# A change to a kernel

A Trainium2 kernel in raw Bass. Each change is traced through the code before it is run; then its result is given, and at the end why.

## The kernel

This version passes the check below. Parts that the changes do not touch are left out, as marked.

~~~python
from contextlib import ExitStack
import concourse.bass as bass
from concourse import mybir
F32 = mybir.dt.float32
F16 = mybir.dt.float16
ALU = mybir.AluOpType
ACT = mybir.ActivationFunctionType
AX = mybir.AxisListType
RMAX = bass.bass_isa.ReduceOp.max
P = 128
LN_EPS = 1e-5
DEG_EPS = 1e-8
# ... lines 13 to 16 left out
def wait(engine, semaphore, count):
    if not (isinstance(count, int) and count <= 0):
        engine.wait_ge(semaphore, count)
def build(nc, x, adj, adjT, wqk, bm, wlT, wgT, wv, woT, gate, sigma, out):
    B, C, N = x.shape
    O = adj.shape[0]
    D = wlT.shape[0]
    PAIRS = B // 2
    CC, OC, NC, DC = C // P, O // P, N // P, D // P
# ... lines 26 to 28 left out
    with ExitStack() as ctx:
        def sb(name, shape, dt=F32):
            return ctx.enter_context(nc.sbuf_tensor(name, [P, *shape], dt))
        def sem(name):
            return ctx.enter_context(nc.semaphore(name))
# ... lines 34 to 36 left out
        neg16 = sb("neg16", [P], F16)
        mask = sb("mask", [OC, O])
        exponent = sb("exponent", [4])
        shift = sb("shift", [1])
        bias_m = sb("bias_m", [OC])
# ... lines 42 to 49 stand in the diff
        scale = sb("scale", [8])
# ... lines 51 to 54 left out
        tiny = sb("tiny", [8])
        eps = sb("eps", [4])
        turn_q, turn_y, turn_o = sb("turn_q", [2]), sb("turn_y", [1]), sb("turn_o", [1])
# ... lines 58 to 66 stand in the diff
        a_row, b_row = sb("a_row", [2, N]), sb("b_row", [2, N])
        vb = sb("vb", [2, N])
        att = sb("att", [2, N])
        att_hi, att_lo = sb("att_hi", [2, NC, N], F16), sb("att_lo", [2, NC, N], F16)
        den_inv = sb("den_inv", [8])
# ... lines 72 to 91 left out
        wl_raw = agg_t[:].rearrange("p j c n -> p (j c n)").rearrange("p (c n) -> p c n", c=DC)
        wg_raw, wv_raw, wo_raw = y[:], o[:], h[:]
        adjT_raw = att[:].rearrange("p a n -> p (a n)")[:, 0:CC * O].rearrange("p (c n) -> p c n", c=CC)
        bank = [ctx.enter_context(nc.psum_tensor(f"bank{i}", [P, 512], F32)) for i in range(8)]
        halves = [b[:].rearrange("p (c n) -> p c n", c=2) for b in bank]
        late = (6, 7, 4, 5)
        names = """x_loaded xr_loaded small_loaded wl_loaded wg_loaded wv_loaded wo_loaded mask_loaded stored
# ... lines 99 to 105 stand in the diff
            exp_done v_mm v_hi_done v_lo_done r_mm mr_done al_done dl_done sl_done ag_done dgr_done sg_done
            kl_done k_done kt_mm kt_hi_done kt_lo_done o_mm o_done o_stat_done o_mv_done o_var_done o_rstd_done
# ... lines 108 to 119 left out
        def _(sp):
            sp.dma_start(adjT_raw, adjT.rearrange("(c p) o -> p c o", p=P)).then_inc(s["small_loaded"], 16)
            sp.dma_start(qk_raw[:], wqk).then_inc(s["small_loaded"], 16)
            sp.dma_start(bias_m[:], bm).then_inc(s["small_loaded"], 16)
            sp.dma_start(knobs[:, 0:1], gate).then_inc(s["small_loaded"], 16)
            sp.dma_start(knobs[:, 1:2], sigma).then_inc(s["small_loaded"], 16)
            def step(p, l1, l0, new):
                q, r = p + 1, p + 2
                if l0:
                    wait(sp, s["y_done"], 4 * q)
                    wait(sp, s["x_loaded"], 16 * (q + 1))
                    sp.dma_start(x_res[:], x_in[:]).then_inc(s["xr_loaded"], 16)
                if new:
                    wait(sp, s["x_lo_done"], 2 * r)
# ... lines 134 to 144 stand in the diff
                        sp.dma_start(out_v[p, j], o[:, 2 * j:2 * j + 2, :]).then_inc(s["stored"], 16)
            pipeline(sp, step)
            sp.wait_ge(s["stored"], 32 * PAIRS)
        @block.tensor
        def _(pe):
            def product(dst, parts, skip=False, first=True):
                n = len(parts)
                for i, (ah, al, bh, bl) in enumerate(parts):
                    pe.matmul(dst, ah, bh, start=(i == 0 and first), stop=False, skip_group_check=skip)
                    pe.matmul(dst, ah, bl, start=False, stop=False, skip_group_check=skip)
                    last = pe.matmul(dst, al, bh, start=False, stop=(i == n - 1), skip_group_check=skip)
                return last
# ... lines 157 to 165 stand in the diff
                q, r = p + 1, p + 2
# ... lines 167 to 173 stand in the diff
                        pe.matmul(bank[b][:], ones16[:], dk_lo[:, n, :].rearrange("p a n -> p (a n)"),
# ... lines 175 to 180 stand in the diff
                        e = slice((g % 4) * P, (g % 4 + 1) * P)
# ... lines 182 to 188 stand in the diff
                        product(bank[g % 4][:], [(hi[:, d, e], lo[:, d, e], ht_hi[:, d, :], ht_lo[:, d, :])
                                                 for d in range(DC)]).then_inc(s["z_mm"], 1)
                        if g == 1 and l0:
                            k_rows()
                    for k in range(4):
                        kind, j = k // 2, k % 2
# ... lines 195 to 203 stand in the diff
                            rows = slice(j * O + c * P, j * O + (c + 1) * P)
                            cols = slice(j * O, (j + 1) * O)
                            last = product(halves[4 + k][:, c, :],
                                           [(z_hi[:, 4 * kind + e, rows], z_lo[:, 4 * kind + e, rows],
# ... lines 208 to 213 stand in the diff
                                                        wvo_hi[:, d, :], wvo_lo[:, d, :]) for d in range(DC)])
# ... lines 215 to 228 left out
                    pe.wait_ge(s["v_lo_done"], 4 * p + 1)
# ... lines 230 to 243 stand in the diff
                            wait(pe, s["mr_done"], 2 * p + 2)
                        else:
                            pe.wait_ge(s["agg_done"], 8 * q + k - 3)
                        product(bank[b][:, 0:O + 1], [(att_hi[:, j, n, m], att_lo[:, j, n, m],
                                                       xw_hi[:, j, n, 0:O + 1], xw_lo[:, j, n, 0:O + 1])
                                                      for n in range(NC)]).then_inc(s["ot_mm"], 1)
# ... lines 250 to 257 left out
                if l0:
                    pe.wait_ge(s["agg_done"], 8 * q + 8)
# ... lines 260 to 264 left out
                if l1:
                    for k in range(4):
                        j, c = k // 2, slice((k % 2) * P, (k % 2 + 1) * P)
# ... lines 268 to 270 left out
                        product(bank[late[k]][:], [(kt_hi[:, j, m, c], kt_lo[:, j, m, c],
# ... lines 272 to 311 stand in the diff
        @block.scalar
# ... lines 313 to 330 stand in the diff
                    j, n = g // NC, g % NC
                    act.wait_ge(s["ab_done"], 2 * q + j + 1)
                    act.wait_ge(s["uv_done"], q + 1)
                    wait(act, s["att_done"], 8 * q + g - 1)
                    act.activation(vb[:, g % 2, :], b_row[:, j, :], ACT.Copy, scale=v_col[:, j, n:n + 1])\
                       .then_inc(s["vb_done"], 1)
                def att_hi_tile(g):
                    wait(act, s["ot_mm"], 8 * q)
# ... lines 339 to 341 left out
                def ab_rows():
                    for j in range(2):
                        act.wait_ge(s["t_done"], 2 * q + j + 1)
# ... lines 345 to 347 left out
                for g in range(8 + 3):
                    if l1 and g < 8:
                        act.wait_ge(s["z_mm"], 8 * p + g + 1)
                        act.activation(z_hi[:, g, :], bank[g % 4][:], ACT.Copy).then_inc(s["z_hi_done"], 1)
# ... lines 352 to 357 left out
                if l1:
                    for k in range(4):
                        act.wait_ge(s["v_mm"], 4 * p + k + 1)
                        act.activation(v_hi[:, k, :], bank[k][:], ACT.Copy).then_inc(s["v_hi_done"], 1)
                    for j in range(2):
                        act.wait_ge(s["clamp_done"], 2 * p + j + 1)
                        act.activation(a_g[:, j], a_g[:, j], ACT.Exp, scale=c_grav[:, 0:1]).then_inc(s["exp_done"], 1)
                if l0:
                    for k in range(8):
# ... lines 367 to 372 stand in the diff
                        act.activation(kt_hi[:, j], halves[4 + j], ACT.Copy).then_inc(s["kt_hi_done"], 1)
                if l0:
                    wait(act, s["h_done"], 4 * q)
                    for k in range(4):
                        act.wait_ge(s["to_mm"], 4 * q + k + 1)
# ... lines 378 to 386 stand in the diff
                if l0:
                    for d in range(DC):
                        act.wait_ge(s["ht_mm"], 4 * q + d + 1)
                        act.activation(ht_hi[:, d, :], bank[d][:], ACT.Copy).then_inc(s["ht_hi_done"], 1)
                if new:
                    act.wait_ge(s["q_rel_done"], r + 1)
                    wait(act, s["att_done"], 8 * r)
                    wait(act, s["vb_done"], 8 * r)
                    act.activation(u_col[:], q_rel[:], ACT.Exp, scale=c_u[:, 0:1])
                    act.activation(v_col[:], q_rel[:], ACT.Exp, scale=c_v[:, 0:1]).then_inc(s["uv_done"], 1)
# ... lines 397 to 401 left out
        def _(dve):
            def scales(cols, ready, done, count):
                lo, hi = cols
                dve.wait_ge(ready, 1)
                dve.tensor_scalar(unscale[:, lo:hi], top_all[:, lo:hi], 1e-30, 1.0 / TOP, ALU.max, ALU.mult)\
                   .then_inc(s["setup_a"], 1)
                dve.wait_ge(s["setup_a"], count)
                dve.reciprocal(scale[:, lo:hi], unscale[:, lo:hi]).then_inc(done, 1)
            def setup0():
# ... lines 411 to 415 left out
                dve.memset(xw_hi[:, :, :, O:OW], 1.0).then_inc(s["consts_set"], 1)
                dve.memset(xw_lo[:, :, :, O:OW], 0.0).then_inc(s["consts_set"], 1)
                dve.memset(shift[:], LN256).then_inc(s["consts_set"], 1)
                dve.wait_ge(s["small_loaded"], 80)
                dve.tensor_reduce(top_part[:, 0:1], adjT_raw, AX.XY, ALU.max, apply_absolute_value=True)
                dve.tensor_reduce(top_part[:, 1:2], qk_raw[:], AX.XY, ALU.max, apply_absolute_value=True)\
                   .then_inc(s["top0"], 1)
                dve.wait_ge(s["consts_set"], 7)
# ... lines 424 to 467 stand in the diff
                dve.scalar_tensor_tensor(out=c_grav[:], in0=unscale[:, 3:4], scalar=unscale[:, 3:4],
                                         in1=tiny[:, 1:2], op0=ALU.mult, op1=ALU.mult)
                dve.scalar_tensor_tensor(out=tiny[:, 6:7], in0=scale[:, 2:3], scalar=NORM_EPS2,
                                         in1=scale[:, 2:3], op0=ALU.mult, op1=ALU.mult).then_inc(s["setup_d"], 1)
# ... lines 472 to 495 stand in the diff
                        dve.tensor_scalar(a_row[:, j, :], bank[b][:], q_max[:, j:j + 1], 0.0, ALU.add, ALU.min)
                        dve.tensor_scalar(b_row[:, j, :], bank[b][:], q_max[:, j:j + 1], 0.0, ALU.add, ALU.max)\
                           .then_inc(s["t_done"], 1)
                def att_tile(g):
                    j, n = g // NC, g % NC
                    dve.wait_ge(s["vb_done"], 8 * q + g + 1)
                    wait(dve, s["att_lo_done"], 8 * q + g - 1)
# ... lines 503 to 505 left out
                for g in range(8 + 2):
                    if l1 and g < 8:
                        dve.wait_ge(s["z_hi_done"], 8 * p + g + 1)
                        dve.tensor_tensor(z_lo[:, g, :], bank[g % 4][:], z_hi[:, g, :], ALU.subtract)\
                           .then_inc(s["z_lo_done"], 1)
                    if l0 and g == 1:
                        t_rows()
                    if l0 and g >= 2:
# ... lines 514 to 520 stand in the diff
                    for k in range(4):
                        j, c = k // 2, k % 2
                        dve.wait_ge(s["s_mm"], 4 * p + j + 1)
                        block_ = halves[4 + j][:, c, c * P:(c + 1) * P]
# ... lines 525 to 540 left out
                    dve.scalar_tensor_tensor(out=sq_glo[:], in0=sq_g[:], scalar=2.0 ** -15, in1=sq_ghi[:],
                                             op0=ALU.mult, op1=ALU.subtract).then_inc(s["sq_glo_done"], 1)
# ... lines 543 to 567 left out
                    for j in range(2):
                        dve.wait_ge(s["r_mm"], p + 1)
# ... lines 570 to 586 stand in the diff
                        last = dve.scalar_tensor_tensor(out=a_g[:, j, c, :], in0=a_g[:, j, c, :], scalar=1.0,
# ... lines 588 to 594 stand in the diff
                    dve.tensor_scalar(deg_g2[:], deg_g[:], DEG_EPS, None, ALU.max).then_inc(s["dgr_done"], 1)
# ... lines 596 to 598 left out
                    dve.reciprocal(deg_g3[:], deg_g2[:]).then_inc(s["dgr_done"], 1)
                    dve.wait_ge(s["dl_done"], 3 * p + 2)
                    dve.reciprocal(deg_l4[:], deg_l3[:]).then_inc(s["dl_done"], 1)
                    dve.wait_ge(s["dgr_done"], 2 * p + 2)
                    dve.tensor_scalar(s_g[:], deg_g3[:], c_wg[:, 0:1], None, ALU.mult).then_inc(s["sg_done"], 1)
# ... lines 604 to 610 stand in the diff
                        dve.tensor_scalar(a_l[:, j, c, :], a_l[:, j, c, :], s_l[:, k:k + 1], None, ALU.mult)\
                           .then_inc(s["kl_done"], 1)
                    dve.wait_ge(s["sg_done"], p + 1)
                    for k in range(4):
                        j, c = k // 2, k % 2
                        dve.wait_ge(s["kl_done"], 4 * p + k + 1)
                        last = dve.scalar_tensor_tensor(out=a_l[:, j, c, :], in0=a_g[:, j, c, :],
                                                        scalar=s_g[:, k:k + 1], in1=a_l[:, j, c, :],
# ... lines 619 to 633 stand in the diff
                        dve.bn_stats(y_stat[:, k, :], y[:, k, :]).then_inc(s["y_stat_done"], 1)
# ... lines 635 to 642 left out
                    wait(dve, s["y_rstd_done"], q)
# ... lines 644 to 648 left out
                if l1:
                    wait(dve, s["stored"], 32 * p)
                    for k in range(4):
                        dve.wait_ge(s["o_mm"], 4 * p + k + 1)
                        dve.scalar_tensor_tensor(out=o[:, k, :], in0=bank[late[k]][:], scalar=c_out[:, 0:1],
                                                 in1=h[:, k, :], op0=ALU.mult, op1=ALU.add).then_inc(s["o_done"], 1)
                if l0:
                    dve.wait_ge(s["y_rstd_done"], q + 1)
                    dve.wait_ge(s["y_mv_done"], q + 1)
                    wait(dve, s["o_done"], 4 * q)
# ... lines 659 to 681 stand in the diff
                    for n in range(2 * NC):
                        last = dve.tensor_scalar(dk_lo[:, n, :], ident16[:], k_lo[:, n:n + 1], None, ALU.mult)
                    last.then_inc(s["dk_done"], 1)
# ... lines 685 to 692 stand in the diff
                        dve.wait_ge(s["o_done"], 4 * p + k + 1)
# ... lines 694 to 709 left out
        def _(pool):
            pool.memset(ident[:], 0.0).then_inc(s["setup_p"], 1)
            pool.memset(exponent[:], -0.5).then_inc(s["setup_p"], 1)
            pool.memset(top_part[:, 5:8], 0.0).then_inc(s["setup_p"], 1)
# ... lines 714 to 717 left out
            def largest(cols, ready, done):
# ... lines 719 to 730 stand in the diff
                    wait(pool, s["ot_mm"], 8 * q)
                    for g in range(8):
                        pool.wait_ge(s["att_hi_done"], 8 * q + g + 1)
                        n = (g // NC, g % NC)
                        pool.tensor_tensor(att_lo[:, n[0], n[1], :], att[:, g % 2, :], att_hi[:, n[0], n[1], :],
                                           ALU.subtract).then_inc(s["att_lo_done"], 1)
                if l1:
                    pool.wait_ge(s["sq_lc_done"], p + 1)
# ... lines 739 to 745 stand in the diff
                            .then_inc(s["x_lo_done"], 1)
                if l0:
# ... lines 748 to 750 left out
# ... lines 751 to 761 stand in the diff
                    pool.wait_ge(s["o_var_done"], p + 1)
                    wait(pool, s["normed"], 2 * p)
                    pool.tensor_tensor(o_rstd[:], o_var[:], exponent[:], ALU.pow).then_inc(s["o_rstd_done"], 1)
            largest((0, 2), s["top0"], s["top0_all"])
# ... lines 766 to 795 left out
~~~

## The check

Each version is built for the chip and then run in the instruction-level simulator with its race detector on. The run must end, and the outputs must be finite and agree with the reference within bounds. A version can fail by a data race, a semaphore race, a deadlock, NaN or inf, wrong values, a read of memory that it has not written, or a refusal by the build. The simulator fills memory that was never written with NaN and refuses most reads of bytes that still belong to an earlier tile.

## Change 1, to the kernel above

~~~diff
--- before.py
+++ after.py
@@ -42,8 +42,8 @@
         wl_hi, wl_lo = sb("wl_hi", [DC, D], F16), sb("wl_lo", [DC, D], F16)
         wg_hi, wg_lo = sb("wg_hi", [DC, D], F16), sb("wg_lo", [DC, D], F16)
         wvo_hi, wvo_lo = sb("wvo_hi", [DC, D], F16), sb("wvo_lo", [DC, D], F16)
-        wm_hi, wm_lo = sb("wm_hi", [CC, O], F16), sb("wm_lo", [CC, O], F16)
-        wqk_hi, wqk_lo = sb("wqk_hi", [CC, 2], F16), sb("wqk_lo", [CC, 2], F16)
+        OW = O + 2
+        wm_hi, wm_lo = sb("wm_hi", [CC, OW], F16), sb("wm_lo", [CC, OW], F16)
         qk_raw = sb("qk_raw", [CC, 2])
         knobs = sb("knobs", [2])
         top_part, top_all = sb("top_part", [8]), sb("top_all", [8])
@@ -58,9 +58,10 @@
         x_in = sb("x_in", [2, CC, N])
         x_res = sb("x_res", [2, CC, N])
         x_hi, x_lo = sb("x_hi", [2, CC, N], F16), sb("x_lo", [2, CC, N], F16)
-        OW = O + 2
         xw_hi, xw_lo = sb("xw_hi", [2, NC, OW], F16), sb("xw_lo", [2, NC, OW], F16)
+        qk = sb("qk", [2 * NC, 2])
         q_part, q_max, q_rel = sb("q_part", [2]), sb("q_max", [2]), sb("q_rel", [2, NC])
+        q_cols = qk[:, :, 0].rearrange("p (j n) -> p j n", j=2)
         k_hi, k_lo = sb("k_hi", [2 * NC], F16), sb("k_lo", [2 * NC], F16)
         dk_hi, dk_lo = sb("dk_hi", [2 * NC, P], F16), sb("dk_lo", [2 * NC, P], F16)
         u_col, v_col = sb("u_col", [2, NC]), sb("v_col", [2, NC])
@@ -99,7 +100,7 @@
             consts_set mask_cut top0 top0_all top1 top1_all topv topv_all scales0 scales1 scalev setup_a
             setup_d setup_p wm_hi_done wqk_hi_done wl_hi_done wvo_hi_done wm_lo_done wqk_lo_done wl_lo_done
             wvo_lo_done wvo_mm sig_a sig_d
-            x_hi_done x_lo_done wx_mm xw_hi_done xw_lo_done qk_mm k_mm k_hi_done k_lo_done dk_done q_part_done q_max_done q_rel_done uv_done
+            x_hi_done x_lo_done wx_mm xw_hi_done xw_lo_done k_mm k_hi_done k_lo_done dk_done q_part_done q_max_done q_rel_done uv_done
             t_done ab_done vb_done att_done att_hi_done att_lo_done ot_mm den_done agg_done to_mm relu_done
             y_done y_stat_done y_mv_done y_var_done y_rstd_done h_done ht_mm ht_hi_done ht_lo_done
             z_mm z_hi_done z_lo_done s_mm sq_l_done sq_lc_done r_l_done sq_g_done sq_ghi_done sq_glo_done diag_g_done diag_r_done g_mm clamp_done
@@ -134,11 +135,11 @@
                     wait(sp, s["xr_loaded"], 16 * r)
                     sp.dma_start(x_in[:], x_v[r]).then_inc(s["x_loaded"], 16)
                 if isinstance(p, int) and p == -2:
-                    sp.dma_start(mask[:], adj.rearrange("(c p) m -> p c m", p=P)).then_inc(s["mask_loaded"], 16)
+                    sp.dma_start(wl_raw, wlT.rearrange("(c p) e -> p c e", p=P)).then_inc(s["wl_loaded"], 16)
+                    sp.dma_start(wg_raw, wgT.rearrange("(c p) e -> p c e", p=P)).then_inc(s["wg_loaded"], 16)
                     sp.dma_start(wv_raw, wv.rearrange("(c p) d -> p c d", p=P)).then_inc(s["wv_loaded"], 16)
                     sp.dma_start(wo_raw, woT.rearrange("(c p) e -> p c e", p=P)).then_inc(s["wo_loaded"], 16)
-                    sp.dma_start(wl_raw, wlT.rearrange("(c p) e -> p c e", p=P)).then_inc(s["wl_loaded"], 16)
-                    sp.dma_start(wg_raw, wgT.rearrange("(c p) e -> p c e", p=P)).then_inc(s["wg_loaded"], 16)
+                    sp.dma_start(mask[:], adj.rearrange("(c p) m -> p c m", p=P)).then_inc(s["mask_loaded"], 16)
                 if l1:
                     for j in range(2):
                         sp.wait_ge(s["normed"], 2 * p + j + 1)
@@ -157,9 +158,10 @@
             def fuse_weights():
                 pe.wait_ge(s["wv_loaded"], 16)
                 pe.wait_ge(s["wo_loaded"], 16)
+                pe.wait_ge(s["t_done"], 2)
                 for d in range(DC):
                     for f in range(DC):
-                        last = pe.matmul(bank[d][:], wv_raw[:, f, d * P:(d + 1) * P], wo_raw[:, f, :],
+                        last = pe.matmul(bank[late[d]][:], wv_raw[:, f, d * P:(d + 1) * P], wo_raw[:, f, :],
                                          start=(f == 0), stop=(f == DC - 1))
                     last.then_inc(s["wvo_mm"], 1)
             def step(p, l1, l0, new):
@@ -167,7 +169,7 @@
                 def k_rows():
                     pe.wait_ge(s["dk_done"], q + 1)
                     for j, b in ((0, 7), (1, 4)):
-                        pe.wait_ge(s["xw_lo_done"], 4 * q + 2 + j)
+                        pe.wait_ge(s["xw_lo_done"], 8 * q + 8)
                         n = slice(j * NC, (j + 1) * NC)
                         pe.matmul(bank[b][:], ones16[:], dk_hi[:, n, :].rearrange("p a n -> p (a n)"),
                                   start=True, stop=False)
@@ -175,6 +177,7 @@
                                   start=False, stop=True).then_inc(s["k_mm"], 1)
                 if l0 and not l1:
                     k_rows()
+                    fuse_weights()
                 if l1:
                     for g in range(8):
                         hi, lo = (wl_hi, wl_lo) if g < 4 else (wg_hi, wg_lo)
@@ -182,7 +185,6 @@
                         if g == 0:
                             if isinstance(p, int) and p == 0:
                                 pe.wait_ge(s["wl_lo_done"], 2)
-                                pe.wait_ge(s["wvo_lo_done"], 4)
                             pe.wait_ge(s["ht_lo_done"], 4 * p + 4)
                         if g >= 4:
                             pe.wait_ge(s["z_lo_done"], 8 * p + g - 3)
@@ -195,9 +197,8 @@
                         pe.wait_ge(s["z_lo_done"], 8 * p + 4 * kind + 4)
                         if k == 0:
                             if l0:
-                                pe.wait_ge(s["q_rel_done"], q + 1)
                                 pe.wait_ge(s["t_done"], 2 * q + 2)
-                                pe.wait_ge(s["xw_lo_done"], 4 * q + 4)
+                                pe.wait_ge(s["xw_lo_done"], 8 * q + 8)
                             else:
                                 pe.wait_ge(s["o_done"], 4 * p)
                         for c in range(OC):
@@ -208,6 +209,8 @@
                                              z_hi[:, 4 * kind + e, cols], z_lo[:, 4 * kind + e, cols])
                                             for e in range(DC)], skip=True, first=(c == 0))
                         last.then_inc(s["s_mm"], 1)
+                    if isinstance(p, int) and p == 0:
+                        pe.wait_ge(s["wvo_lo_done"], 4)
                     def v_product(k):
                         rows = slice(k * P, (k + 1) * P)
                         pe_last = product(bank[k][:], [(ht_hi[:, d, rows], ht_lo[:, d, rows],
@@ -230,14 +233,12 @@
                     pe.matmul(bank[0][:], ones[:], diag_r[:].rearrange("p a n -> p (a n)"),
                               start=True, stop=True).then_inc(s["r_mm"], 1)
                 if l0:
-                    if isinstance(p, int) and p == -1:
-                        pe.wait_ge(s["wvo_lo_done"], 4)
                     for k in range(8):
                         j, m = k // NC, slice((k % NC) * P, (k % NC + 1) * P)
                         b = (1, 2, 3, 0)[k % 4]
                         pe.wait_ge(s["att_lo_done"], 8 * q + 4 * j + 4)
                         if k == 0:
-                            pe.wait_ge(s["xw_lo_done"], 4 * q + 4)
+                            pe.wait_ge(s["xw_lo_done"], 8 * q + 8)
                         if k < 3:
                             wait(pe, s["v_lo_done"], 4 * p + k + 2)
                         elif k == 3:
@@ -272,40 +273,28 @@
                                                       v_hi[:, 2 * j + m, :], v_lo[:, 2 * j + m, :])
                                                      for m in range(OC)]).then_inc(s["o_mm"], 1)
                 if new:
-                    for k in range(4):
-                        j = k // 2
-                        if k == 0:
-                            if isinstance(p, int) and p == -2:
-                                pe.wait_ge(s["wm_lo_done"], 1)
-                        if k % 2 == 0:
+                    if isinstance(p, int) and p == -2:
+                        pe.wait_ge(s["wm_lo_done"], 1)
+                        pe.wait_ge(s["wqk_lo_done"], 1)
+                    for k in range(8):
+                        j, n = k // NC, slice((k % NC) * P, (k % NC + 1) * P)
+                        if isinstance(p, int) and p == -1 and k < 4:
+                            pe.wait_ge(s["wvo_lo_done"], k + 1)
+                        if k % 4 == 0:
                             pe.wait_ge(s["x_lo_done"], 2 * r + j + 1)
-                        wait(pe, s["o_done"], 4 * p + k + 1)
-                        for i in range(2):
-                            n = slice((2 * (k % 2) + i) * P, (2 * (k % 2) + i + 1) * P)
-                            last = product(halves[late[k]][:, i, :],
-                                           [(x_hi[:, j, c, n], x_lo[:, j, c, n], wm_hi[:, c, :], wm_lo[:, c, :])
-                                            for c in range(CC)])
-                        last.then_inc(s["wx_mm"], 1)
-                if isinstance(p, int) and p == -2:
-                    fuse_weights()
+                        if k < 4:
+                            wait(pe, s["o_done"], 4 * p + k + 1)
+                        else:
+                            pe.wait_ge(s["xw_lo_done"], 8 * r + k - 3)
+                        product(bank[late[k % 4]][:, 0:OW],
+                                [(x_hi[:, j, c, n], x_lo[:, j, c, n], wm_hi[:, c, :], wm_lo[:, c, :])
+                                 for c in range(CC)]).then_inc(s["wx_mm"], 1)
                 if l0:
                     pe.wait_ge(s["h_done"], 4 * q + 4)
                     for d in range(DC):
                         for k in range(4):
                             last = pe.transpose(bank[d][:, k * P:(k + 1) * P], h[:, k, d * P:(d + 1) * P], ident[:])
                         last.then_inc(s["ht_mm"], 1)
-                if new:
-                    if isinstance(p, int) and p == -2:
-                        pe.wait_ge(s["wqk_lo_done"], 1)
-                    pe.wait_ge(s["xw_lo_done"], 4 * r + 1)
-                    for j in range(2):
-                        for n in range(NC):
-                            cols = slice(n * P, (n + 1) * P)
-                            at = 2 * (j * NC + n)
-                            last = product(bank[6][:, at:at + 2],
-                                           [(x_hi[:, j, c, cols], x_lo[:, j, c, cols], wqk_hi[:, c, :], wqk_lo[:, c, :])
-                                            for c in range(CC)])
-                    last.then_inc(s["qk_mm"], 1)
             pe.wait_ge(s["consts_set"], 7)
             pe.wait_ge(s["setup_p"], 5)
             pipeline(pe, step)
@@ -313,18 +302,18 @@
         def _(act):
             def split_setup0():
                 act.wait_ge(s["scales0"], 1)
-                act.activation(wm_hi[:], adjT_raw, ACT.Copy, scale=scale[:, 0:1]).then_inc(s["wm_hi_done"], 1)
-                act.activation(wqk_hi[:], qk_raw[:], ACT.Copy, scale=scale[:, 1:2]).then_inc(s["wqk_hi_done"], 1)
+                act.activation(wm_hi[:, :, 0:O], adjT_raw, ACT.Copy, scale=scale[:, 0:1]).then_inc(s["wm_hi_done"], 1)
+                act.activation(wm_hi[:, :, O:OW], qk_raw[:], ACT.Copy, scale=scale[:, 1:2]).then_inc(s["wqk_hi_done"], 1)
                 act.activation(tiny[:, 0:1], knobs[:, 0:1], ACT.Exp, scale=-1.0)
                 act.activation(tiny[:, 1:2], knobs[:, 1:2], ACT.Exp, scale=-2.0).then_inc(s["sig_a"], 1)
             def split_setup1():
                 act.wait_ge(s["scales1"], 1)
                 act.activation(wl_hi[:], wl_raw, ACT.Copy, scale=scale[:, 2:3]).then_inc(s["wl_hi_done"], 1)
                 act.activation(wg_hi[:], wg_raw, ACT.Copy, scale=scale[:, 3:4]).then_inc(s["wl_hi_done"], 1)
+            def wvo_hi_tile(d):
                 act.wait_ge(s["scalev"], 1)
-                for d in range(DC):
-                    act.activation(wvo_hi[:, d, :], bank[d][:], ACT.Copy, scale=scale[:, 4:5])\
-                       .then_inc(s["wvo_hi_done"], 1)
+                act.activation(wvo_hi[:, d, :], bank[late[d]][:], ACT.Copy, scale=scale[:, 4:5])\
+                   .then_inc(s["wvo_hi_done"], 1)
             def step(p, l1, l0, new):
                 q, r = p + 1, p + 2
                 def vb_tile(g):
@@ -367,6 +356,8 @@
                         act.wait_ge(s["den_done"], 8 * q + k + 1)
                         act.activation(agg_t[:, k // NC, k % NC, :], bank[(1, 2, 3, 0)[k % 4]][:, 0:O], ACT.Copy,
                                        scale=den_inv[:, k:k + 1]).then_inc(s["agg_done"], 1)
+                        if k >= 4 and isinstance(p, int) and p == -1:
+                            wvo_hi_tile(k - 4)
                 if l1:
                     for j in range(2):
                         act.wait_ge(s["kt_mm"], 2 * p + j + 1)
@@ -378,9 +369,9 @@
                         act.activation(y[:, k, :], bank[(k + 1) % 4][:], ACT.Relu, bias=bias_m[:, k % 2:k % 2 + 1],
                                        scale=unscale[:, 0:1]).then_inc(s["relu_done"], 1)
                 if new:
-                    for k in range(4):
-                        act.wait_ge(s["wx_mm"], 4 * r + k + 1)
-                        act.activation(xw_hi[:, k // 2, 2 * (k % 2):2 * (k % 2) + 2, 0:O], halves[late[k]], ACT.Copy)\
+                    for k in range(8):
+                        act.wait_ge(s["wx_mm"], 8 * r + k + 1)
+                        act.activation(xw_hi[:, k // NC, k % NC, 0:O], bank[late[k % 4]][:, 0:O], ACT.Copy)\
                            .then_inc(s["xw_hi_done"], 1)
                 if isinstance(p, int) and p == -2:
                     split_setup1()
@@ -424,44 +415,47 @@
                 scales((0, 2), s["top0_all"], s["scales0"], 1)
                 dve.wait_ge(s["wm_hi_done"], 1)
                 dve.wait_ge(s["scales0"], 1)
-                dve.scalar_tensor_tensor(out=wm_lo[:], in0=adjT_raw, scalar=scale[:, 0:1], in1=wm_hi[:],
+                dve.scalar_tensor_tensor(out=wm_lo[:, :, 0:O], in0=adjT_raw, scalar=scale[:, 0:1], in1=wm_hi[:, :, 0:O],
                                          op0=ALU.mult, op1=ALU.subtract).then_inc(s["wm_lo_done"], 1)
                 dve.wait_ge(s["wqk_hi_done"], 1)
-                dve.scalar_tensor_tensor(out=wqk_lo[:], in0=qk_raw[:], scalar=scale[:, 1:2], in1=wqk_hi[:],
+                dve.scalar_tensor_tensor(out=wm_lo[:, :, O:OW], in0=qk_raw[:], scalar=scale[:, 1:2], in1=wm_hi[:, :, O:OW],
                                          op0=ALU.mult, op1=ALU.subtract).then_inc(s["wqk_lo_done"], 1)
                 dve.tensor_scalar(c_u[:], unscale[:, 1:2], 1.0, None, ALU.mult)
                 dve.tensor_scalar(c_v[:], unscale[:, 1:2], SLOPE, None, ALU.mult)
                 dve.tensor_scalar(c_a[:], unscale[:, 1:2], 1.0 - SLOPE, None, ALU.mult)
                 dve.tensor_scalar(c_b[:], unscale[:, 1:2], SLOPE - 1.0, None, ALU.mult).then_inc(s["setup_d"], 1)
-            def setup1():
+            def scales_w():
                 dve.wait_ge(s["wl_loaded"], 16)
                 dve.tensor_reduce(top_part[:, 2:3], wl_raw, AX.XY, ALU.max, apply_absolute_value=True)
                 dve.wait_ge(s["wg_loaded"], 16)
                 dve.tensor_reduce(top_part[:, 3:4], wg_raw, AX.XY, ALU.max, apply_absolute_value=True)\
                    .then_inc(s["top1"], 1)
                 scales((2, 4), s["top1_all"], s["scales1"], 2)
-                dve.wait_ge(s["wvo_mm"], DC)
-                for d in range(DC):
-                    last = dve.tensor_reduce(tiny[:, 2 + d:3 + d], bank[d][:], AX.X, ALU.max, apply_absolute_value=True)
-                last.then_inc(s["sig_d"], 1)
-                dve.wait_ge(s["sig_d"], 1)
-                dve.tensor_reduce(top_part[:, 4:5], tiny[:, 2:2 + DC], AX.X, ALU.max).then_inc(s["topv"], 1)
-                scales((4, 5), s["topv_all"], s["scalev"], 3)
+            def split_w():
                 for i, (lo, hi, raw) in enumerate(((wl_lo, wl_hi, wl_raw), (wg_lo, wg_hi, wg_raw))):
                     dve.wait_ge(s["wl_hi_done"], i + 1)
                     dve.scalar_tensor_tensor(out=lo[:], in0=raw, scalar=scale[:, 2 + i:3 + i], in1=hi[:],
                                              op0=ALU.mult, op1=ALU.subtract).then_inc(s["wl_lo_done"], 1)
-                dve.wait_ge(s["scalev"], 1)
-                for d in range(DC):
+            def split_wvo(k):
+                if k < 4:
+                    dve.wait_ge(s["wvo_mm"], k + 1)
+                    dve.tensor_reduce(tiny[:, 2 + k:3 + k], bank[late[k]][:], AX.X, ALU.max,
+                                      apply_absolute_value=True).then_inc(s["sig_d"], 1)
+                elif k == 4:
+                    dve.wait_ge(s["sig_d"], 4)
+                    dve.tensor_reduce(top_part[:, 4:5], tiny[:, 2:2 + DC], AX.X, ALU.max).then_inc(s["topv"], 1)
+                    scales((4, 5), s["topv_all"], s["scalev"], 3)
+                for d in {5: (0,), 6: (1,), 7: (2, 3)}.get(k, ()):
                     dve.wait_ge(s["wvo_hi_done"], d + 1)
-                    dve.scalar_tensor_tensor(out=wvo_lo[:, d, :], in0=bank[d][:], scalar=scale[:, 4:5],
+                    dve.scalar_tensor_tensor(out=wvo_lo[:, d, :], in0=bank[late[d]][:], scalar=scale[:, 4:5],
                                              in1=wvo_hi[:, d, :], op0=ALU.mult, op1=ALU.subtract)\
                        .then_inc(s["wvo_lo_done"], 1)
+            def constants():
                 dve.wait_ge(s["sig_a"], 1)
                 dve.tensor_scalar(tiny[:, 6:7], tiny[:, 0:1], 1.0, None, ALU.add).then_inc(s["sig_d"], 1)
-                dve.wait_ge(s["sig_d"], 2)
+                dve.wait_ge(s["sig_d"], 5)
                 dve.reciprocal(tiny[:, 7:8], tiny[:, 6:7]).then_inc(s["sig_d"], 1)
-                dve.wait_ge(s["sig_d"], 3)
+                dve.wait_ge(s["sig_d"], 6)
                 dve.tensor_scalar(c_wl[:], tiny[:, 7:8], 256.0, None, ALU.mult)
                 dve.tensor_scalar(c_wg[:], tiny[:, 7:8], -256.0, 256.0, ALU.mult, ALU.add)
                 dve.tensor_scalar(c_out[:], unscale[:, 4:5], 1.0 / 256.0, None, ALU.mult)
@@ -472,24 +466,23 @@
                 dve.wait_ge(s["setup_d"], 2)
                 dve.tensor_scalar(c_norm[:], ones[:, 0:4], tiny[:, 6:7], None, ALU.mult).then_inc(s["setup_d"], 1)
                 dve.wait_ge(s["setup_d"], 3)
+                dve.wait_ge(s["mask_cut"], 1)
             def step(p, l1, l0, new):
                 q, r = p + 1, p + 2
                 def den(k):
-                    if l0:
-                        dve.wait_ge(s["ot_mm"], 8 * q + k + 1)
-                        wait(dve, s["agg_done"], 8 * p + k + 1)
-                        dve.reciprocal(den_inv[:, k:k + 1], bank[(1, 2, 3, 0)[k % 4]][:, O:O + 1])\
-                           .then_inc(s["den_done"], 1)
+                    dve.wait_ge(s["ot_mm"], 8 * q + k + 1)
+                    wait(dve, s["agg_done"], 8 * p + k + 1)
+                    dve.reciprocal(den_inv[:, k:k + 1], bank[(1, 2, 3, 0)[k % 4]][:, O:O + 1])\
+                       .then_inc(s["den_done"], 1)
                 def v_lo_tile(k):
                     dve.wait_ge(s["v_hi_done"], 4 * p + k + 1)
                     dve.tensor_tensor(v_lo[:, k, :], bank[k][:], v_hi[:, k, :], ALU.subtract)\
                        .then_inc(s["v_lo_done"], 1)
                 def xw_lo_tile(k):
-                    if new:
-                        dve.wait_ge(s["xw_hi_done"], 4 * r + k + 1)
-                        n = slice(2 * (k % 2), 2 * (k % 2) + 2)
-                        dve.tensor_tensor(xw_lo[:, k // 2, n, 0:O], halves[late[k]], xw_hi[:, k // 2, n, 0:O],
-                                          ALU.subtract).then_inc(s["xw_lo_done"], 1)
+                    dve.wait_ge(s["xw_hi_done"], 8 * r + k + 1)
+                    dve.tensor_copy(qk[:, k, :], bank[late[k % 4]][:, O:OW])
+                    dve.tensor_tensor(xw_lo[:, k // NC, k % NC, 0:O], bank[late[k % 4]][:, 0:O],
+                                      xw_hi[:, k // NC, k % NC, 0:O], ALU.subtract).then_inc(s["xw_lo_done"], 1)
                 def t_rows():
                     for j, b in ((0, 7), (1, 4)):
                         dve.wait_ge(s["k_mm"], 2 * q + j + 1)
@@ -514,7 +507,7 @@
                         att_tile(g - 2)
                 if new:
                     dve.wait_ge(s["x_loaded"], 16 * (r + 1))
-                    wait(dve, s["qk_mm"], r)
+                    wait(dve, s["wx_mm"], 8 * r)
                     for j in range(2):
                         dve.tensor_copy(x_hi[:, j], x_in[:, j]).then_inc(s["x_hi_done"], 1)
                 if l1:
@@ -570,17 +563,19 @@
                         for c in range(OC):
                             last = dve.tensor_tensor(a_l[:, j, c, :], halves[0][:, j, :], mask[:, c, :], ALU.mult)
                         last.then_inc(s["mr_done"], 1)
-                    den(0)
+                    if l0:
+                        den(0)
                     for k in range(4):
                         j, c = k // 2, k % 2
                         dve.wait_ge(s["mr_done"], 2 * p + j + 1)
                         last = dve.scalar_tensor_tensor(out=a_l[:, j, c, :], in0=halves[4 + j][:, c, :], scalar=0.0,
                                                         in1=a_l[:, j, c, :], op0=ALU.max, op1=ALU.mult,
                                                         accum_out=deg_l[:, k:k + 1])
-                        if k == 1:
+                        if k == 1 and l0:
                             den(1)
                     last.then_inc(s["al_done"], 1)
-                    den(2)
+                    if l0:
+                        den(2)
                     for k in range(4):
                         j, c = k // 2, k % 2
                         dve.wait_ge(s["exp_done"], 2 * p + j + 1)
@@ -588,7 +583,8 @@
                                                         in1=mask[:, c, :], op0=ALU.mult, op1=ALU.mult,
                                                         accum_out=deg_g[:, k:k + 1])
                     last.then_inc(s["ag_done"], 1)
-                    den(3)
+                    if l0:
+                        den(3)
                     dve.wait_ge(s["al_done"], p + 1)
                     dve.tensor_tensor(deg_l2[:], deg_l[:], r_l[:], ALU.mult).then_inc(s["dl_done"], 1)
                     dve.wait_ge(s["ag_done"], p + 1)
@@ -604,7 +600,8 @@
                     dve.wait_ge(s["dl_done"], 3 * p + 3)
                     dve.scalar_tensor_tensor(out=s_l[:], in0=deg_l4[:], scalar=c_wl[:, 0:1], in1=r_l[:],
                                              op0=ALU.mult, op1=ALU.mult).then_inc(s["sl_done"], 1)
-                    den(4)
+                    if l0:
+                        den(4)
                     dve.wait_ge(s["sl_done"], p + 1)
                     for k in range(4):
                         j, c = k // 2, k % 2
@@ -619,15 +616,19 @@
                                                         op0=ALU.mult, op1=ALU.add)
                         if c == 1:
                             last.then_inc(s["k_done"], 1)
-                            den(5 + j)
-                    den(7)
+                            if l0:
+                                den(5 + j)
+                    if l0:
+                        den(7)
                     for j in range(2):
                         dve.wait_ge(s["kt_hi_done"], 2 * p + j + 1)
                         dve.tensor_tensor(kt_lo[:, j], halves[4 + j], kt_hi[:, j], ALU.subtract)\
                            .then_inc(s["kt_lo_done"], 1)
-                else:
+                elif l0:
                     for k in range(8):
                         den(k)
+                        split_wvo(k)
+                    constants()
                 if l0:
                     def y_stat_tile(k):
                         dve.wait_ge(s["y_done"], 4 * q + k + 1)
@@ -659,23 +660,23 @@
                     for k in range(4):
                         dve.tensor_scalar(h[:, k, :], y[:, k, :], y_mv[:, k, 0:1], y_rstd[:, k:k + 1],
                                           ALU.subtract, ALU.mult).then_inc(s["h_done"], 1)
-                for k in range(4):
-                    xw_lo_tile(k)
                 if isinstance(p, int) and p == -2:
-                    setup1()
+                    scales_w()
+                if new:
+                    wait(dve, s["uv_done"], r)
+                    for k in range(8):
+                        xw_lo_tile(k)
                 if l0:
                     for d in range(DC):
                         dve.wait_ge(s["ht_hi_done"], 4 * q + d + 1)
                         dve.tensor_tensor(ht_lo[:, d, :], bank[d][:], ht_hi[:, d, :], ALU.subtract)\
                            .then_inc(s["ht_lo_done"], 1)
                 if new:
-                    dve.wait_ge(s["qk_mm"], r + 1)
-                    qk = bank[6][:, 0:4 * NC].rearrange("p (j n a) -> p j n a", j=2, a=2)
-                    dve.tensor_reduce(q_part[:], qk[:, :, :, 0], AX.X, ALU.max).then_inc(s["q_part_done"], 1)
-                    k_cols = bank[6][:, 0:4 * NC].rearrange("p (n a) -> p n a", a=2)[:, :, 1]
-                    dve.tensor_copy(k_hi[:], k_cols).then_inc(s["k_hi_done"], 1)
+                    dve.wait_ge(s["xw_lo_done"], 8 * r + 8)
+                    dve.tensor_reduce(q_part[:], q_cols, AX.X, ALU.max).then_inc(s["q_part_done"], 1)
+                    dve.tensor_copy(k_hi[:], qk[:, :, 1]).then_inc(s["k_hi_done"], 1)
                     dve.wait_ge(s["k_hi_done"], r + 1)
-                    dve.tensor_tensor(k_lo[:], k_cols, k_hi[:], ALU.subtract).then_inc(s["k_lo_done"], 1)
+                    dve.tensor_tensor(k_lo[:], qk[:, :, 1], k_hi[:], ALU.subtract).then_inc(s["k_lo_done"], 1)
                     for n in range(2 * NC):
                         dve.tensor_scalar(dk_hi[:, n, :], ident16[:], k_hi[:, n:n + 1], None, ALU.mult)
                     dve.wait_ge(s["k_lo_done"], r + 1)
@@ -685,8 +686,10 @@
                     dve.wait_ge(s["q_max_done"], r + 1)
                     wait(dve, s["uv_done"], r)
                     for j in range(2):
-                        last = dve.tensor_scalar(q_rel[:, j, :], qk[:, j, :, 0], q_max[:, j:j + 1], None, ALU.subtract)
+                        last = dve.tensor_scalar(q_rel[:, j, :], q_cols[:, j, :], q_max[:, j:j + 1], None, ALU.subtract)
                     last.then_inc(s["q_rel_done"], 1)
+                    if isinstance(p, int) and p == -2:
+                        split_w()
                 if l1:
                     wait(dve, s["o_rstd_done"], p)
                     for k in range(4):
@@ -719,12 +722,10 @@
                 pool.wait_ge(ready, 1)
                 pool.partition_all_reduce(top_all[:, cols[0]:cols[1]], top_part[:, cols[0]:cols[1]], P, RMAX)\
                     .then_inc(done, 1)
-            def setup1():
+            def cut_mask():
                 pool.wait_ge(s["mask_loaded"], 16)
                 pool.affine_select(out=mask[:], in_=mask[:], compare_op=ALU.not_equal, fill=0.0, base=0,
                                    pattern=[[P, OC], [-1, O]], channel_multiplier=1).then_inc(s["mask_cut"], 1)
-                largest((2, 4), s["top1"], s["top1_all"])
-                largest((4, 5), s["topv"], s["topv_all"])
             def step(p, l1, l0, new):
                 q, r = p + 1, p + 2
                 if l0:
@@ -739,7 +740,9 @@
                     wait(pool, s["sl_done"], p)
                     pool.tensor_tensor(r_l[:], sq_lc[:], exponent[:], ALU.pow).then_inc(s["r_l_done"], 1)
                 if new:
-                    wait(pool, s["qk_mm"], r)
+                    if isinstance(p, int) and p == -1:
+                        largest((4, 5), s["topv"], s["topv_all"])
+                    wait(pool, s["wx_mm"], 8 * r)
                     for j in range(2):
                         pool.wait_ge(s["x_hi_done"], 2 * r + j + 1)
                         pool.tensor_tensor(x_lo[:, j], x_in[:, j], x_hi[:, j], ALU.subtract)\
@@ -751,11 +754,13 @@
                     wait(pool, s["h_done"], 4 * q)
                     pool.tensor_tensor(y_rstd[:], y_var[:], exponent[:], ALU.pow).then_inc(s["y_rstd_done"], 1)
                 if isinstance(p, int) and p == -2:
-                    setup1()
+                    largest((2, 4), s["top1"], s["top1_all"])
                 if new:
                     pool.wait_ge(s["q_part_done"], r + 1)
                     pool.tensor_tensor(turn_q[:], q_part[:], q_part[:], ALU.add)
                     pool.partition_all_reduce(q_max[:], q_part[:], P, RMAX).then_inc(s["q_max_done"], 1)
+                if isinstance(p, int) and p == -2:
+                    cut_mask()
                 if l1:
                     pool.wait_ge(s["o_mv_done"], p + 1)
                     pool.tensor_tensor(o_var[:], o_mv[:, :, 1], eps[:], ALU.add).then_inc(s["o_var_done"], 1)
~~~

### Trace

1. Hunks in order.
- `wm_hi/lo` widen to `OW = O + 2`; `wqk_hi/lo` go; `OW` moves up.
- `qk` ([2*NC, 2] fp32) and the view `q_cols` are added; semaphore `qk_mm` goes.
- SP reorders five setup DMAs, with `mask` last.
- PE: `fuse_weights` moves to step p=-1 into `bank[late[d]]` (6,7,4,5) behind `t_done >= 2`. `xw_lo_done` counts go from 4 to 8 per step. The `wvo_lo_done` waits move. The x·w product becomes eight products of OW columns, and the bank 6 qk product goes.
- ACT: `wm_hi` is filled in two column ranges, `xw_hi` in eight tiles, and `wvo_hi_tile` sits in the aggregate loop.
- DVE: `setup1` splits into `scales_w`, `split_w`, `split_wvo` and `constants`; `xw_lo_tile` also copies qk; `den` is guarded at its callers.
- Pool: `largest((2,4))`, `largest((4,5))` and `cut_mask` are separated.

2. Shapes and names. The code implies O=256, N=512, NC=4, DC=4. Each product writes 258 fp32 columns, inside the 512 of one bank. `wm_hi[:, :, 0:O]` matches `adjT_raw` and `wm_hi[:, :, O:OW]` matches `qk_raw` ([CC,2]). PE waits `wm_lo_done` and `wqk_lo_done` before the first product, so both ranges of both halves are written. The old local `qk = bank[6]...` in the DVE step is deleted, so the name resolves to the outer tensor. `qk[:, :, 0]` has a uniform step of 2, so splitting it into (j n) is legal, and tile index j*NC+n matches. Growth is about 64 bytes a partition, so no space sum is needed.

3. Step p=-2 (r=0): is there a cycle in the new order? PE issues k=0..3 into banks 6,7,4,5, then at k=4 waits `xw_lo_done >= 1`. DVE first runs `scales_w`: it needs `wl_loaded`, `wg_loaded` and `top1_all`. Pool reaches `largest((2,4), ...)` after `x_lo`, which needs only `x_hi_done`, already issued by DVE. `setup_a` reaches 2 as `scales(..., 2)` expects. DVE then runs eight tiles, each waiting `xw_hi_done >= k+1` from ACT, which waits only `wx_mm`. ACT reaches `split_setup1` after tile 7, by which time `scales1` is on its way. `split_w` sits after `q_rel`, which needs `q_max_done`; Pool supplies that before `cut_mask`. All waits are fed.

4. Bank reuse in that loop. Product k=4 overwrites bank 6 after `xw_lo_done >= 8r+1`. That increment stands on the tensor_tensor after `dve.tensor_copy(qk[:, k, :], ...)`, which is earlier on the same engine. ACT's read precedes both by `xw_hi_done`. ACT on tile k+1 and DVE on tile k use different banks, which the Trainium skill's PSUM page on bank collisions requires. A later step's k<4 waits `o_done 4p+k+1`, the last DVE read of `bank[late[k]]`.

5. Can DVE read `qk` stale? `q_part`, `k_hi`, `k_lo` and `q_rel` read it after `dve.wait_ge(s["xw_lo_done"], 8 * r + 8)`. The skill's VectorE page says a same-engine read after write needs a semaphore; this one sits on a later instruction of a queue that the tensor engine page calls strict FIFO, and the final tensor_tensor follows every copy. Only DVE reads `qk`, and its next overwrite comes after `wait(dve, s["uv_done"], r)`, which follows `q_rel_done`.

6. Step p=-1 (q=0): `fuse_weights`. `k_rows` waits `xw_lo_done >= 8`, so all tiles are out of banks 6,7,4,5, then writes 7 and 4. `pe.wait_ge(s["t_done"], 2)` covers the DVE reads of both, since `t_done` rises after `b_row`. ACT takes its rows from SBUF. DVE reaches `t_rows` at g=1 without needing `wvo_mm`. Overwriting 6,7,4,5 is therefore ordered.

7. The raw aliases. `o` holds wv and `h` holds wo. DVE writes `h` at p=-1 after `split_wvo` has waited `wvo_mm` up to 4; `o` is written at p=0. `wl_raw` is in `agg_t`, written by ACT after `den_done`, which DVE raises after `split_w`. `wg_raw` is in `y`, written by relu, later still. ACT's own reads raise `wl_hi_done`, for which `split_w` waits before DVE raises `den_done`.

8. The interleave at p=-1, by hand. k=0..3: `den(k)`, then the reduction with `wvo_mm >= k+1`; `sig_d` reaches 4. k=4: `den(4)` needs `ot_mm >= 5`; PE needs `agg_done >= 1`, fed by den 0. DVE then raises `topv` and waits `topv_all`. Pool is past its eight `att_lo` tiles, on which the output products already depend, and runs `largest((4, 5), ...)` next. `setup_a` becomes 3.
ACT finishes aggregate 4 (`den_done` 5 came earlier), then takes `scalev` and `wvo_hi_tile(0)`. DVE k=5 takes `wvo_hi_done >= 1`; k=6 takes 2; k=7 takes 3 and 4, after `den(7)` released aggregate 7. No cycle arises.

9. Would the dropped DVE wait on `scalev` expose `scale[:, 4:5]`? `wvo_hi_done` follows ACT's `act.wait_ge(s["scalev"], 1)`, so the reciprocal has completed by then. ACT on bank late[d+1] and DVE on late[d] are disjoint, and `den` uses banks 0 to 3.

10. Pool's `largest((4,5))` is under `if new` at p=-1, the step that loads pair r=1, and that load needs PAIRS of at least 2. B is not printed. The multi-step pipeline makes several pairs likely. Its position before `x_lo` is harmless: DVE issues `x_hi` before `den`, and PE needs `x_lo_done` only later.

11. PE at p=-1, new: k<4 waits `wvo_lo_done >= k+1`, so late[k] is free; `o_done` counts there are 0 or less. At p=0 the z products use banks 0..3 behind `ht_lo_done`, and the removed `wvo_lo_done` wait returns before `v_product`, the first reader of `wvo`.

12. Removed `q_rel_done` before s products: it protected bank 6, now guarded by `xw_lo_done 8q+8`. `x_hi` and `x_lo` overwrites wait `wx_mm 8*r`, all eight products of the previous step, which include the q and k columns.

13. `constants`: `sig_d` goes 4, 5, 6, matching its waits, and `setup_d` waits 2 and 3. It runs in the only step with l0 and not l1, before p=0 uses c_wl, c_out or c_grav. `mask_cut` is waited there, ahead of the first mask read in l1. Each `den` call is now under `if l0`, as its body was.

14. Weighing: no fault stands in the printed lines; the unprinted pair count is the residue. The riskiest new access is fusing into banks 7 and 4 straight after `k_rows`, closed by `pe.wait_ge(s["t_done"], 2)`. The version is expected to pass.

Verdict before the run: it passes the check (chance of passing: 85 in 100).

### Result

The version passed the check.

## Why change 1 passed

A near version deadlocked:

~~~text
DeadlockException: Deadlock detected!
simulate(): machine quiescent with 76 timeline(s) still parked — deadlock:
  core 0 I-168: parked on SemWait { wait: SyncWait { sync_type: semaphore, id: 138, ant_name: Some("xw_lo_done"), wait_mode: sem_ge_imm, wait_value: Some(1), wait_reg: None }, receive_overhead_ns: 29 }
~~~

From that version to this one (the hunks that bear on the fault; 4 others are left out):

~~~diff
--- before.py
+++ after.py
@@ -471,9 +471,8 @@
                 q, r = p + 1, p + 2
                 def den(k):
-                    if l0:
-                        dve.wait_ge(s["ot_mm"], 8 * q + k + 1)
-                        wait(dve, s["agg_done"], 8 * p + k + 1)
-                        dve.reciprocal(den_inv[:, k:k + 1], bank[(1, 2, 3, 0)[k % 4]][:, O:O + 1])\
-                           .then_inc(s["den_done"], 1)
+                    dve.wait_ge(s["ot_mm"], 8 * q + k + 1)
+                    wait(dve, s["agg_done"], 8 * p + k + 1)
+                    dve.reciprocal(den_inv[:, k:k + 1], bank[(1, 2, 3, 0)[k % 4]][:, O:O + 1])\
+                       .then_inc(s["den_done"], 1)
                 def v_lo_tile(k):
                     dve.wait_ge(s["v_hi_done"], 4 * p + k + 1)
@@ -614,11 +617,13 @@
                         if c == 1:
                             last.then_inc(s["k_done"], 1)
-                            den(5 + j)
-                    den(7)
+                            if l0:
+                                den(5 + j)
+                    if l0:
+                        den(7)
                     for j in range(2):
                         dve.wait_ge(s["kt_hi_done"], 2 * p + j + 1)
                         dve.tensor_tensor(kt_lo[:, j], halves[4 + j], kt_hi[:, j], ALU.subtract)\
                            .then_inc(s["kt_lo_done"], 1)
-                else:
+                elif l0:
                     for k in range(8):
                         den(k)
~~~

It could most easily have broken in the first step, p = -2, where the weight split now shares a branch with the denominators. `split_wvo(0)` waits `wvo_mm >= 1`, and the tensor engine raises `wvo_mm` only in `fuse_weights()`, under `if l0 and not l1:`, one step later and behind `xw_lo_done >= 8`. The line that keeps this right is `elif l0:`. With it the vector queue skips the loop at p = -2 and goes on to `scales_w()` and the eight `xw_lo_tile(k)`.

The near version had `else:`, with the guard inside `den`. At p = -2 `den(0)` did nothing, but `split_wvo(0)` was still issued, and the vector queue stopped there, ahead of every `xw_lo_tile`. The tensor engine reached k = 4 of the x products and parked on `pe.wait_ge(s["xw_lo_done"], 8 * r + k - 3)`, which is 1 at r = 0. The message prints that wait and value. The vector engine's own park on `wvo_mm` is not in the printed part of the message; it follows from the order of the code.

The deciding rule comes from the code: a wait must not be issued on an in-order queue ahead of work that its producer needs. The trn2 chip was not run.

The trace in hindsight. Steps 3 and 8 decided it: step 3 walks the first step with "DVE first runs `scales_w`", and step 8 places `split_wvo` at p = -1. Neither quotes `elif l0:`, the line that makes both true; step 13 comes nearest with "the only step with l0 and not l1". Step 10 rested on the unprinted pair count ("B is not printed"), and the reading of p = -2 and p = -1 rests on the left-out `pipeline`. The pass settles the step 10 doubt for the tested shape: `largest((4, 5), ...)` is reached at p = -1.

To carry over. When one-time setup work moves into a pipelined step's branch, check for every combination of the step's flags, the first step included, that the branch issues its waits only where the producer runs without needing later work of the same queue.
